# Router logits of the expert layer moved from split hi/lo products to full fp32 matmuls, one column tile per K chunk, with a new transposed fp32 copy of the activations

A Trainium2 kernel in raw Bass, reviewed for correctness before it was run.

## The reference

~~~python
import numpy as np
import jax
import jax.numpy as jnp
def _softmax(x, axis=-1):
    return jax.nn.softmax(x, axis=axis)
def _gelu(x):
    return jax.nn.gelu(x, approximate=True)
def _silu(x):
    return jax.nn.silu(x)
def _sigmoid(x):
    return jax.nn.sigmoid(x)
def _layernorm(x, axis=-1, eps=1e-05):
    m = jnp.mean(x, axis=axis, keepdims=True)
    v = jnp.var(x, axis=axis, keepdims=True)
    return (x - m) / jnp.sqrt(v + eps)
def _scatter_add(tgt, idx, src, axis=0):
    return tgt.at[idx].add(src)
def _segment_sum(src, seg, n):
    return jax.ops.segment_sum(src, seg, n)
kernel_name = 'mk_gnn_ffn_d1_gnn_r32_635c2d'
def setup_inputs(seed: int=0):
    np.random.seed(seed)
    _w = jnp.asarray
    def _rec_inputs():
        import jax
        import jax.numpy as jnp
        _gk = jax.random.key(seed)
        x = -8.776e-05 + 1 * jax.random.normal(jax.random.fold_in(_gk, 1), (10000, 512), jnp.float32)
        src = jax.random.randint(jax.random.fold_in(_gk, 2), (5000,), 0, 10000, jnp.int32)
        dst = jax.random.randint(jax.random.fold_in(_gk, 3), (5000,), 0, 10000, jnp.int32)
        _o = jnp.argsort(dst, stable=True)
        src = src[_o]
        dst = dst[_o]
        edge_type_2 = jax.random.randint(jax.random.fold_in(_gk, 12), (5000,), 0, 2, jnp.int32)
        return (x, src, dst, edge_type_2)
    x, src, dst, edge_type_2 = _rec_inputs()
    def _L0_gnn_setup():
        import jax, jax.numpy as jnp
        import numpy as np
        NUM_RELATIONS = 2
        NUM_BASES = 30
        HIDDEN = 512
        N_NODES = 10000
        N_EDGES = 5000
        def rgcn_gate_layer(x, row, col, edge_type, basis, att, gate_w, root, bias):
            H = x.shape[1]
            w = jnp.einsum('rb,bio->rio', att, basis)
            x_j = x[col]
            msgs = []
            for r in range(NUM_RELATIONS):
                gate = jax.nn.sigmoid(x_j @ gate_w[r, :, 0])
                msgs.append(gate[:, None] * x_j @ w[r])
            msg = jnp.where((edge_type == 0)[:, None], msgs[0], msgs[1])
            agg = jax.ops.segment_sum(msg, row, num_segments=x.shape[0])
            return agg + x @ root + bias
        key = jax.random.key(seed)
        ks = jax.random.split(key, 16)
        H, R, B = (HIDDEN, NUM_RELATIONS, NUM_BASES)
        bound = 1.0 / np.sqrt(B * H)
        u = lambda k, shape: jax.random.uniform(k, shape, jnp.float32, -bound, bound)
        inp = {'x': jax.random.normal(ks[0], (N_NODES, H), jnp.float32), 'edge_index': jax.random.randint(ks[1], (2, N_EDGES), 0, N_NODES, jnp.int32), 'edge_type': jax.random.randint(ks[2], (N_EDGES,), 0, R, jnp.int32), 'basis1': u(ks[3], (B, H, H)), 'att1': u(ks[4], (R, B)), 'gate_w1': u(ks[5], (R, H, 1)), 'root1': u(ks[6], (H, H)), 'bias1': u(ks[7], (H,)), 'basis2': u(ks[8], (B, H, H)), 'att2': u(ks[9], (R, B)), 'gate_w2': u(ks[10], (R, H, 1)), 'root2': u(ks[11], (H, H)), 'bias2': u(ks[12], (H,))}
        return inp
    _L0_gnn_all = _L0_gnn_setup()
    _L0_gnn_in = {k: v for k, v in _L0_gnn_all.items() if k in ('basis1', 'att1', 'gate_w1', 'root1', 'bias1', 'basis2', 'att2', 'gate_w2', 'root2', 'bias2')}
    del _L0_gnn_all
    def _L0_ffn_setup():
        import jax, jax.numpy as jnp
        import numpy as np
        B, S, D, F, E, NS, K = (2, 64, 512, 64, 8, 2, 2)
        key = jax.random.key(seed)
        ks = jax.random.split(key, 6)
        scale = 0.02
        def p(k, shape):
            return jax.random.normal(k, shape, jnp.float32) * scale
        return {'x': jax.random.normal(ks[0], (B, S, D), jnp.float32), 'gate_w': p(ks[1], (E, D)), 'gate_b': jnp.zeros((E,), jnp.float32), 'sw1': p(ks[2], (NS, F, D)), 'sb1': jnp.zeros((NS, F), jnp.float32), 'sw2': p(ks[3], (NS, D, F)), 'sb2': jnp.zeros((NS, D), jnp.float32), 'rw1': p(ks[4], (E, F, D)), 'rb1': jnp.zeros((E, F), jnp.float32), 'rw2': p(ks[5], (E, D, F)), 'rb2': jnp.zeros((E, D), jnp.float32)}
    _L0_ffn_all = _L0_ffn_setup()
    _L0_ffn_in = {k: v for k, v in _L0_ffn_all.items() if k in ('gate_w', 'gate_b', 'sw1', 'sb1', 'sw2', 'sb2', 'rw1', 'rb1', 'rw2', 'rb2')}
    del _L0_ffn_all
    return {'x': x, 'src': src, 'dst': dst, 'edge_type_2': edge_type_2, 'L0_gnn_basis1': _L0_gnn_in['basis1'], 'L0_gnn_att1': _L0_gnn_in['att1'], 'L0_gnn_gate_w1': _L0_gnn_in['gate_w1'], 'L0_gnn_root1': _L0_gnn_in['root1'], 'L0_gnn_bias1': _L0_gnn_in['bias1'], 'L0_gnn_basis2': _L0_gnn_in['basis2'], 'L0_gnn_att2': _L0_gnn_in['att2'], 'L0_gnn_gate_w2': _L0_gnn_in['gate_w2'], 'L0_gnn_root2': _L0_gnn_in['root2'], 'L0_gnn_bias2': _L0_gnn_in['bias2'], 'L0_ffn_gate_w': _L0_ffn_in['gate_w'], 'L0_ffn_gate_b': _L0_ffn_in['gate_b'], 'L0_ffn_sw1': _L0_ffn_in['sw1'], 'L0_ffn_sb1': _L0_ffn_in['sb1'], 'L0_ffn_sw2': _L0_ffn_in['sw2'], 'L0_ffn_sb2': _L0_ffn_in['sb2'], 'L0_ffn_rw1': _L0_ffn_in['rw1'], 'L0_ffn_rb1': _L0_ffn_in['rb1'], 'L0_ffn_rw2': _L0_ffn_in['rw2'], 'L0_ffn_rb2': _L0_ffn_in['rb2']}
def reference(x, src, dst, edge_type_2, L0_gnn_basis1, L0_gnn_att1, L0_gnn_gate_w1, L0_gnn_root1, L0_gnn_bias1, L0_gnn_basis2, L0_gnn_att2, L0_gnn_gate_w2, L0_gnn_root2, L0_gnn_bias2, L0_ffn_gate_w, L0_ffn_gate_b, L0_ffn_sw1, L0_ffn_sb1, L0_ffn_sw2, L0_ffn_sb2, L0_ffn_rw1, L0_ffn_rb1, L0_ffn_rw2, L0_ffn_rb2):
    import jax
    import jax.numpy as jnp
    def _L0_gnn_ref(x, edge_index, edge_type, basis1, att1, gate_w1, root1, bias1, basis2, att2, gate_w2, root2, bias2):
        import jax, jax.numpy as jnp
        import numpy as np
        NUM_RELATIONS = 2
        NUM_BASES = 30
        HIDDEN = 512
        N_NODES = 10000
        N_EDGES = 5000
        def rgcn_gate_layer(x, row, col, edge_type, basis, att, gate_w, root, bias):
            H = x.shape[1]
            w = jnp.einsum('rb,bio->rio', att, basis)
            x_j = x[col]
            msgs = []
            for r in range(NUM_RELATIONS):
                gate = jax.nn.sigmoid(x_j @ gate_w[r, :, 0])
                msgs.append(gate[:, None] * x_j @ w[r])
            msg = jnp.where((edge_type == 0)[:, None], msgs[0], msgs[1])
            agg = jax.ops.segment_sum(msg, row, num_segments=x.shape[0])
            return agg + x @ root + bias
        row, col = (edge_index[0], edge_index[1])
        h = jax.nn.relu(rgcn_gate_layer(x, row, col, edge_type, basis1, att1, gate_w1, root1, bias1))
        out = rgcn_gate_layer(h, row, col, edge_type, basis2, att2, gate_w2, root2, bias2)
        return out
    def _L0_ffn_ref(x, gate_w, gate_b, sw1, sb1, sw2, sb2, rw1, rb1, rw2, rb2):
        import jax, jax.numpy as jnp
        import numpy as np
        B, S, D, F, E, NS, K = (2, 64, 512, 64, 8, 2, 2)
        b, s, d = x.shape
        t = x.reshape(-1, d)
        T = t.shape[0]
        hs = jax.nn.gelu(jnp.einsum('td,nfd->ntf', t, sw1) + sb1[:, None, :], approximate=False)
        shared = jnp.einsum('ntf,ndf->td', hs, sw2) + sb2.sum(axis=0)
        logits = t @ gate_w.T + gate_b
        probs = jax.nn.softmax(logits, axis=-1)
        top_v, top_i = jax.lax.top_k(probs, K)
        cw = jnp.zeros_like(probs).at[jnp.arange(T)[:, None], top_i].add(top_v)
        hr = jax.nn.gelu(jnp.einsum('td,efd->etf', t, rw1) + rb1[:, None, :], approximate=False)
        oe = jnp.einsum('etf,edf->etd', hr, rw2) + rb2[:, None, :]
        routed = jnp.einsum('etd,te->td', oe, cw)
        return (shared + routed).reshape(b, s, d)
    edge_index = jnp.stack([src, dst])
    x = x + _L0_gnn_ref(_layernorm(x, axis=-1), edge_index, edge_type_2, L0_gnn_basis1, L0_gnn_att1, L0_gnn_gate_w1, L0_gnn_root1, L0_gnn_bias1, L0_gnn_basis2, L0_gnn_att2, L0_gnn_gate_w2, L0_gnn_root2, L0_gnn_bias2)
    x = x + _L0_ffn_ref(_layernorm(x, axis=-1)[None], L0_ffn_gate_w, L0_ffn_gate_b, L0_ffn_sw1, L0_ffn_sb1, L0_ffn_sw2, L0_ffn_sb2, L0_ffn_rw1, L0_ffn_rb1, L0_ffn_rw2, L0_ffn_rb2)[0]
    return x
_drawn_inputs = setup_inputs
def setup_inputs(seed=0):
    import zlib
    import numpy as np
    out = dict(_drawn_inputs(seed))
    spreads = {'L0_ffn_gate_b': (0.0, 0.59),
     'L0_ffn_sb1': (0.0, 0.676),
     'L0_ffn_sb2': (0.0, 0.1),
     'L0_ffn_rb1': (0.0, 0.8),
     'L0_ffn_rb2': (0.0, 0.281)}
    factors = {'L0_gnn_basis1': 8.0,
     'L0_gnn_att1': 8.0,
     'L0_gnn_gate_w1': 26.628,
     'L0_gnn_root1': 8.0,
     'L0_gnn_bias1': 8.0,
     'L0_gnn_basis2': 8.0,
     'L0_gnn_att2': 8.0,
     'L0_gnn_gate_w2': 38.203,
     'L0_gnn_root2': 7.123,
     'L0_gnn_bias2': 8.0,
     'L0_ffn_rw1': 4.964,
     'L0_ffn_rw2': 4.666}
    for name, (base, spread) in spreads.items():
        noise = np.random.default_rng([zlib.crc32(name.encode()), seed]).standard_normal(out[name].shape)
        drawn = base * np.exp(spread * noise) if base else spread * noise
        out[name] = jnp.asarray(drawn.astype(out[name].dtype))
    for name, factor in factors.items():
        out[name] = (out[name] * factor).astype(out[name].dtype)
    return out
~~~

## The kernel before

This version passed the check below.

Parts that the change does not touch are left out, as marked.

~~~python
from contextlib import ExitStack
import concourse.bass as bass
from concourse import mybir
F32 = mybir.dt.float32
F32R = mybir.dt.float32r
I32 = mybir.dt.int32
I16 = mybir.dt.int16
ALU = mybir.AluOpType
ACT = mybir.ActivationFunctionType
AX_X = mybir.AxisListType.X
P = 128
EPS = 1e-5
class Pos:
    def __init__(self, k, i=None, step=0):
        self.k, self.i, self.step = k, i, step
    def __add__(self, n):
        return Pos(self.k + n, self.i, self.step)
    def times(self, a, b=0):
        c = a * self.k + b
        return c if self.i is None else self.i * (a * self.step) + c
    def div(self, n):
        assert self.step % n == 0
# ... lines 23 to 29 left out
def gnn_moe_kernel(nc, x, src, dst, etype, basis, att, gate_w, root, bias,
                   moe_gate_wT, moe_gate_b, w1T, sb1, rb1, w2T, sb2, rb2, out):
    N, H = x.shape
    E = src.shape[0]
    KC = H // P
    QT = 4
    NB = basis[0].shape[0]
    R = att[0].shape[0]
    NE = rb1.shape[0]
    FH = w1T.shape[1]
    FC = FH // P
    NT = N // P + 1
    TAIL = N - P
    NG = NT // 2
    assert N % P and NT == 2 * NG + 1 and NT % 8 == 7
    PW = 2 * P
    NPAIR = (E + R * (PW - 1)) // PW
    ET = 2 * NPAIR
    assert NPAIR % 2 == 1
    ER, EC = 125, E // 125
    ISUB = 120 // NB
    BP = NB * ISUB
    BMAIN = BP // 16 * 16
    CS = P // 4
    EARLY = 28
    TURN_AT, REPEATS_AT, W_SPLIT_AT = 34, 42, [68, 64]
    LEADS = {19: -4, 15: -3, 11: -2, 0: -1}
    TRASH = N
    NQ = N // (4 * P) + 1
    QLAST = 3
    LATE, LATE2 = 5, 11
    NA, NC = NT - LATE, NT - LATE2
# ... lines 62 to 64 left out
    SA, SB, SL, SC, SD, SE = "A", "B", "late A", "C", "D", "late C"
    FORMED = [0, 2]
    y1 = nc.dram_tensor("y1", (N + PW, H), F32, kind="Internal").ap()
    z = nc.dram_tensor("z", (N + PW, H), F32, kind="Internal").ap()
    records = nc.dram_tensor("records", (P * ET + P * EC, 2), I32, kind="Internal").ap()
    src_rows = nc.dram_tensor("src_rows", (ET, P), I16, kind="Internal").ap()
    w_dram = [nc.dram_tensor(f"w_dram{l}", (R * ISUB, P, H), F32, kind="Internal").ap() for l in range(2)]
    ctx = ExitStack()
    with ctx:
        base = nc.sbuf_base + (-nc.sbuf_base) % 64
        top = [base]
        def place(name, shape, dt=F32, at=None):
            size = 2 if dt == I16 else 4
            for n in shape[1:]:
# ... lines 79 to 126 left out
        fill_rec = sb("fill_rec", [P, ET, 2], I32)
        zeros = sb("zeros", [P, H])
        gw = sb("gw", [P, KC, NE])
        gbias = sb("gbias", [P, NE])
        b1 = sb("b1", [P, FC])
# ... lines 132 to 137 left out
        common = top[0]
        w1h, e1 = place("w1h", [P, KC, FH], F32R, at=common)
        w1l, e2 = place("w1l", [P, KC, FH], F32R, at=e1)
        w2l, e3 = place("w2l", [P, FC, H], F32R, at=e2)
        w2h, e4 = place("w2h", [P, FC, H], F32R, at=e3)
        stage_w1, _ = place("stage_w1", [P, KC, FH], at=e1)
        stage_w2, _ = place("stage_w2", [P, FC, H], at=e2)
        root1h, a1 = place("root1h", [P, KC, H], F32R, at=common)
        root1l, a2 = place("root1l", [P, KC, H], F32R, at=a1)
        basis_t, a3 = place("basis_t", [BP, 2, 4, H], at=a2)
        wevac, a4 = place("wevac", [P, 2, 2, H], at=a3)
        th_b, a5 = place("th_b", [P, 2, H], F32R, at=a3)
        tl_b, a6 = place("tl_b", [P, 2, H], F32R, at=a5)
        assert a6 <= a4 and e3 <= a3 <= e4
        late = max(e4, a4)
# ... lines 153 to 157 left out
        row_src = sb("row_src", [P, ET * P], I16)
        stage0, s1 = place("stage0", [P, KC, H], at=m_at)
        assert s1 <= top[0]
        late_out, _ = place("late_out", [P, 2, H], at=m_at)
        xy_at = top[0]
        xin = sb("xin", [P, 4, 2, H])
        yout_at = top[0]
        yout = sb("yout", [P, 2, 2, H])
        xn_at = top[0]
        xn_a = sb("xn_a", [P, 2, H])
        th_a, tl_a = sb("th", [P, 2, H], F32R), sb("tl", [P, 2, H], F32R)
        xe_at = top[0]
        gx = sb("gx", [P, 6, H])
        xn_e = sb("xn_e", [P, 4, H])
        eh_at = top[0]
        eh, el = sb("eh", [P, 2, H], F32R), sb("el", [P, 2, H], F32R)
        same_at = top[0]
        same = sb("same", [P, 2, 2, PW], F32R)
        msg = sb("msg", [P, 4, H])
        stage1, s2 = place("stage1", [P, KC, H], at=xe_at)
        assert s2 <= top[0]
        scratch_at = top[0]
        scratch = sb("scratch", [P, H])
        assert top[0] <= nc.sbuf_usable_end, (top[0], nc.sbuf_usable_end)
        th, tl = (th_a, th_b), (tl_a, tl_b)
        xr, f1 = place("xr", [P, 2, QT, H], at=xe_at)
        cwt, f2 = place("cwt", [P, 2, QT * P], F32R, at=f1)
        tn, f3 = place("tn", [P, QT, H], at=eh_at)
        zr, f4 = place("zr", [P, 4, QT, H], at=root2_end)
        tth, f5 = place("tth", [P, 2, KC, QT * P], F32R, at=late)
        ttl, f6 = place("ttl", [P, 2, KC, QT * P], F32R, at=xy_at)
        gel, f7 = place("gel", [P, 2, QT * P], at=yout_at)
        gsc, f8 = place("gsc", [P, 2, QT * P], at=f7)
        gth, f9 = place("gth", [P, FC, QT * P], F32R, at=m_at)
        gtl, f10 = place("gtl", [P, FC, QT * P], F32R, at=xn_at)
        lgt, f11 = place("lgt", [P, QT * P], at=f10)
        assert f2 <= eh_at and f3 <= same_at and f4 <= m_at and f5 <= root2_end
        assert f6 <= yout_at and f8 <= xn_at and f9 <= xy_at and f11 <= xe_at
        top[0] = same_at
        gwp = sb("gwp", [P, KC, P], F32R)
        lgs = sb("lgs", [P, QT, NE])
        qbn = sb("qbn", [P, 2, QT, 6])
        qmv = sb("qmv", [P, 2, QT, 2])
        qrstd = sb("qrstd", [P, 2, QT])
        qnmr = sb("qnmr", [P, 2, QT])
        lg = sb("lg", [P, QT, NE])
        lg2 = sb("lg2", [P, QT, NE])
        mx = sb("mx", [P, QT])
        ex = sb("ex", [P, QT, NE])
        sm = sb("sm", [P, QT])
        rc = sb("rc", [P, QT])
        pr = sb("pr", [P, QT, NE])
        mx8 = sb("mx8", [P, QT, 8])
        topv = sb("topv", [P, QT, 8])
        rest = sb("rest", [P, QT, NE])
        cw = sb("cw", [P, QT, NE])
        cwh = sb("cwh", [P, QT, NE], F32R)
        cw3 = sb("cw3", [P, QT, 4, P // 4])
        assert top[0] <= scratch_at, (top[0], scratch_at)
        bank = [ctx.enter_context(nc.psum_tensor(f"bank{i}", [P, 512], F32)) for i in range(8)]
        tpb, outb, wb, cnt = bank[0:2], bank[2:4], bank[4:6], bank[6]
        downb = [*wb, *tpb]
        spreadb = [bank[7], *wb, cnt]
        def sem(name):
            return ctx.enter_context(nc.semaphore(name))
# ... lines 223 to 278 left out
        s_dup = sem("repeats_counted")
        s_qbn = sem("group_moments")
        s_qag = sem("group_mean_and_variance")
        s_qrs = sem("group_rstd")
        s_rt = sem("router_step")
        s_stw = sem("expert_weights_loaded")
        s_ewh = sem("expert_weights_hi")
        s_ewl = sem("expert_weights_lo")
        s_sm2 = sem("moe_small_loaded")
        s_qs = sem("moe_small_made")
        s_zin = [sem(f"z_loaded{i}") for i in range(4)]
        s_xr = [sem(f"x_loaded{i}") for i in range(2)]
        s_zx = sem("z_plus_x")
        s_zadd = [sem(f"z_added{i}") for i in range(4)]
        s_qst = sem("group_stats")
        s_qn = sem("group_normalised")
        s_qtp = sem("group_transposed")
        s_qth = sem("group_hi")
        s_qtl = sem("group_lo")
        s_up = sem("up_done")
        s_ge = sem("gelu_done")
        s_bc = sem("weight_spread")
        s_gs = sem("weighted")
        s_gh = sem("hidden_hi")
        s_gl = sem("hidden_lo")
        s_lg = sem("logits_done")
        s_lgt = sem("logits_evacuated")
        s_lgx = sem("logits_by_token")
        s_l2 = sem("logits_shifted")
        s_ex = sem("exp_done")
        s_cw3 = sem("weights_known")
        s_cwt = sem("weights_transposed")
        s_ct = sem("weights_ready")
        s_dn = sem("down_done")
        s_oe = sem("out_written")
        s_ost = [sem(f"out_stored{i}") for i in range(4)]
        def wait_apart(eng, sem, value):
# ... lines 316 to 323 left out
        START = {SA: A0, SB: B0, SL: L0 - NA, SC: C0, SD: D0, SE: E0 - NC}
        NODES_BEFORE = {SA: 0, SL: 0, SC: NT, SE: NT}
        PAIRS_BEFORE = {SB: 0, SD: NPAIR}
        LAYER = {SA: 0, SB: 0, SL: 0, SC: 1, SD: 1, SE: 1}
        LAST = {SA: NA - 1, SC: NC - 1}
        STORES = [[(n // 2 + 1 - i) // 2 for i in range(2)] for n in (NA, NC)]
# ... lines 330 to 375 left out
        LATE_DMAS = (LATE + 1) // 2
# ... lines 377 to 400 left out
        def walk_groups(eng, group):
# ... lines 402 to 406 left out
            for q in range(NQ - 4, NQ):
                group(Pos(q))
        def tiles_of(q):
            return QLAST if q.i is None and q.k == NQ - 1 else QT
        def missing(q):
            return q.i is None and q.k >= NQ
        FIRST = 3
# ... lines 414 to 420 left out
        def z_added(eng, q):
            if q.i is None and q.k < FIRST:
                eng.wait_ge(s_zx, q.k + 1)
            else:
                wait(eng, s_zadd[q.mod(4)], q.div(4).times(16, 16 if q.mod(4) == 3 else 0))
        block = ctx.enter_context(nc.Block())
        @block.sync
        def _(sp):
# ... lines 429 to 496 left out
            def zero_late_rows(layer):
                for table, r in zero_rows[layer]:
                    n = min(P, N + PW - r)
                    sp.dma_start(table[r:r + n, :], zeros[0:n, :]).then_inc(s_zero_rows, 16)
            def flush_stores(phase):
                store_pair(phase, Pos(LAST[phase] // 2))
# ... lines 503 to 521 left out
            zero_late_rows(0)
            sp.dma_start(gw[:], moe_gate_wT.rearrange("(k p) e -> p k e", p=P)).then_inc(s_sm2, 16)
            sp.dma_start(gbias[:], moe_gate_b.rearrange("(a e) -> a e", a=1).to_broadcast([P, NE])).then_inc(s_sm2, 16)
            sp.dma_start(b1[:, 0:1], sb1.rearrange("n (f a) -> (n f) a", a=1)).then_inc(s_sm2, 16)
# ... lines 526 to 543 left out
            def load_group(table, q):
                if missing(q):
                    return
                wait(sp, s_ost[q.mod(4)], q.div(4).times(16))
                sp.dma_start(zr[:, q.mod(4), 0:tiles_of(q), :], q_rows(table, q)).then_inc(s_zin[q.mod(4)], 16)
            def load_x(q):
                wait(sp, s_zx, q.times(1, -1))
                sp.dma_start(xr[:, q.mod(2), :, :], q_rows(x, q)).then_inc(s_xr[q.mod(2)], 16)
            def store_group(q):
# ... lines 553 to 577 left out
        def _(pool):
            pool.memset(ident[:], 0.0).then_inc(s_pool, 1)
            pool.memset(ones[:], 1.0).then_inc(s_pool, 1)
            pool.memset(zeros[:], 0.0).then_inc(s_pool, 1)
            pool.memset(fill_rec[:], 0).then_inc(s_pool, 1)
            pool.iota(e_iota[:], [[1, EC]], base=0, channel_multiplier=EC,
                      allow_small_or_imprecise_dtypes=True).then_inc(s_pool, 1)
            pool.iota(t_iota[:], [[1, NPAIR + 1]], base=0, channel_multiplier=0,
                      allow_small_or_imprecise_dtypes=True).then_inc(s_pool, 1)
            pool.iota(trash_f[:].rearrange("p (u j) -> p u j", j=2), [[0, NPAIR], [P, 2]], base=TRASH, channel_multiplier=1,
                      allow_small_or_imprecise_dtypes=True).then_inc(s_pool, 1)
            pool.memset(lo_row[:], 1.0).then_inc(s_pool, 1)
            pool.memset(minus_half[:], -0.5)
# ... lines 591 to 743 left out
            def add_x(q):
                pool.wait_ge(s_zin[q.k], 16)
                pool.wait_ge(s_xr[q.k % 2], 16 * (q.k // 2 + 1))
                zq = zr[:, q.k, :, :]
                pool.tensor_tensor(zq, zq, xr[:, q.k % 2, :, :], ALU.add).then_inc(s_zx, 1)
            def add_z(q):
                wait(pool, s_zin[q.mod(4)], q.div(4).times(16, 16))
                pool.dma_start(zr[:, q.mod(4), 0:tiles_of(q), :], q_rows(z, q),
                               accum_op=ALU.add).then_inc(s_zadd[q.mod(4)], 16)
            for g in LATE2_PAIRS[:3]:
                add_late2(g)
            pool.wait_ge(s_zx, 1)
            add_x(Pos(1))
            for g in LATE2_PAIRS[3:]:
# ... lines 758 to 768 left out
        def _(act):
            act.wait_ge(s_root[0], 16)
            act.activation(root1h[:], stage0[:], ACT.Copy).then_inc(s_rooth, 1)
            def norm(st):
                par, j = st.gg.mod(4), st.t.mod(2)
# ... lines 774 to 780 left out
            def hi(st):
# ... lines 782 to 784 left out
                f = ACT.Relu if st.layer else ACT.Copy
                act.activation(th_a[:, s, :], tpb[s][:], f).then_inc(s_hi, 1)
            def edge_hi(pr):
                for b in range(2):
                    wait(act, s_tp, pr.T + b + 1)
                    wait(act, s_mm, pr.T - 2)
                    act.activation(th[pr.own][:, b, :], tpb[(pr.T + b) % 2][:], ACT.Copy).then_inc(s_hi, 1)
            def edge_xn(pr):
                for e in (pr.e, pr.e + 1):
# ... lines 794 to 804 left out
            def edge_gated(pr):
# ... lines 806 to 811 left out
                for j in range(2):
                    act.activation(eh[:, j, :], xn_e[:, s + j, :], ACT.Copy, scale=gate[:, s + j:s + j + 1]).then_inc(s_eh, 1)
            def message(pr, j):
                e = pr.e + j
                wait(act, s_mm, pr.T + j + 1)
                wait(act, s_scat[j], 16 * (pr.U - 1))
                act.activation(msg[:, e % 4, :], outb[(pr.T + j) % 2][:], ACT.Copy).then_inc(s_msg, 1)
            def w_evac(c):
                u = c.div(2)
                wait(act, s_w, c.times(1, 1))
                if c.mod(2) == 0:
                    wait(act, s_wst[u.mod(2)], u.div(2).times(64))
                act.activation(wevac[:, u.mod(2), c.mod(2), :], wb[c.mod(2)][:], ACT.Copy).then_inc(s_wv, 1)
            def w_hi(layer, m):
                act.wait_ge(s_wl, 32 * (layer + 1))
                act.activation(wrh[:, m, :], wrl[:, m, :].bitcast(F32), ACT.Copy).then_inc(s_wh, 1)
            def expert_hi(n):
                act.wait_ge(s_stw, 32)
                o, i = (w1h, stage_w1) if n < FC else (w2h, stage_w2)
                m = slice(512 * (n % FC), 512 * (n % FC) + 512)
                o, i = (t[:].rearrange("p k f -> p (k f)")[:, m] for t in (o, i))
                act.activation(o, i, ACT.Copy).then_inc(s_ewh, 1)
            def pair_step(phase, u):
                a1, a2, a3 = (pair_at(phase, u + n) for n in (1, 2, 3))
# ... lines 836 to 847 left out
            def step(st):
# ... lines 849 to 859 left out
                if st.t.i is None:
                    if st.phase == SA and st.t.k == 1:
                        act.wait_ge(s_root[1], 16)
                        act.activation(root2h[:], stage1[:], ACT.Copy).then_inc(s_rooth, 1)
                    if 0 <= st.t.k - W_SPLIT_AT[st.layer] < R * ISUB // 2:
                        for m in range(2):
# ... lines 866 to 885 left out
            for u in range(NPAIR):
                pair_step(SD, u)
            hi(late2_steps[0])
            message(Pair(SD, NPAIR - 1), 1)
            def q_norm(q):
                n = tiles_of(q)
                wait(act, s_qst, q.times(1, 1))
                wait(act, s_qtp, q.times(KC))
                for j in range(n):
                    act.activation(tn[:, j, :], zr[:, q.mod(4), j, :], ACT.Identity,
                                   bias=qnmr[:, q.mod(2), j:j + 1],
                                   scale=qrstd[:, q.mod(2), j:j + 1]).then_inc(s_qn, 1)
            def q_hi(q, k):
                n = tiles_of(q)
                wait(act, s_qtp, q.times(KC, k + 1))
                if k == 0:
                    wait(act, s_dn, q.times(QT, -QT))
                act.activation(tth[:, q.mod(2), k, 0:n * P], tpb[k % 2][:, 0:n * P], ACT.Copy).then_inc(s_qth, 1)
            def gelu(q, c):
                n = tiles_of(q) * P
                u = 5 * q.k + c
                wait(act, s_up, q.times(FC, c + 1))
                wait(act, s_gl, q.times(FC, c - 1))
                act.activation(gel[:, u % 2, 0:n], outb[u % 2][:, 0:n], ACT.Gelu,
                               bias=b1[:, c:c + 1]).then_inc(s_ge, 1)
            def g_hi(q, c):
                n = tiles_of(q) * P
                if c == 0:
                    wait(act, s_ge, q.times(FC, 1))
                    wait(act, s_dn, q.times(QT))
                    source = gel[:, (5 * q.k) % 2, 0:n]
                else:
                    wait(act, s_gs, q.times(NE // 2, c))
                    source = gsc[:, (c - 1) % 2, 0:n]
                act.activation(gth[:, c, 0:n], source, ACT.Copy).then_inc(s_gh, 1)
            def q_exp(q):
                n = tiles_of(q)
                wait(act, s_l2, q.times(1, 1))
                act.activation(ex[:, 0:n, :], lg2[:, 0:n, :], ACT.Exp).then_inc(s_ex, 1)
            def q_logits(q):
                n = tiles_of(q) * P
                wait(act, s_lg, q.times(1, 1))
                act.activation(lgt[:, 0:n], bank[7][:, 0:n], ACT.Copy).then_inc(s_lgt, 1)
            def q_weights(q):
                n = tiles_of(q) * P
                wait(act, s_cwt, q.times(1, 1))
                act.activation(cwt[:, q.mod(2), 0:n], bank[7][:, 0:n], ACT.Copy).then_inc(s_ct, 1)
            def group(q):
                nxt = q + 1
# ... lines 935 to 969 left out
        def _(pe):
            def product(out_ap, hi_t, lo_t, hi_m, lo_m, ks, start=True, stop=True):
                ks = list(ks)
                for k in ks:
# ... lines 974 to 980 left out
            pe.matmul(cnt[0:ER, 0:1], before[0:ER, 0:ER], e_scan[:, EC - 1:EC], start=True, stop=True)
            pe.matmul(cnt[:, 1:2], ones[0:ER, :], e_scan[:, EC - 1:EC], start=True, stop=True).then_inc(s_cnt, 1)
            def transpose(st):
                s = st.T.mod(2)
# ... lines 985 to 1032 left out
            def w_rows(c, layer):
                wait(pe, s_bin[c.mod(2)], c.div(2).times(32, 32))
                wait(pe, s_wv, c.times(1, -1))
                for j in range(4):
                    ins = pe.matmul(wb[c.mod(2)][32 * j:32 * j + 32, :], att_block[layer][:], basis_t[:, c.mod(2), j, :],
                                    start=True, stop=True, tile_position=(0, 32 * j))
                ins.then_inc(s_w, 1)
            def step(st):
                a1 = later(st, 1)
                lead = lead_in(st)
                if st.phase == SA and st.t.i is None and st.t.k == TURN_AT:
                    pe.wait_ge(s_slots, 2)
                    pe.transpose(bank[7][0:ET, 0:P], src_slot[:], ident[:]).then_inc(s_turned, 1)
                if a1:
                    transpose(a1)
# ... lines 1048 to 1073 left out
            transpose(Step(SC, Pos(0)))
            walk(pe, SC, step)
            for u in range(NPAIR):
                pair_step(SD, u)
            transpose(late2_steps[0])
            for st in late2_steps:
                if not is_tail(st):
                    transpose(Step(SE, st.t + 1))
                multiply(st)
            scattered(pe, 1)
            pe.wait_ge(s_y, 2 * NT)
            pe.wait_ge(s_ewl, 2 * FC)
            pe.wait_ge(s_qs, 1)
            def q_transpose(q, k):
                n = tiles_of(q)
                if k == 0:
                    wait(pe, s_qn, q.times(QT, n))
                wait(pe, s_qtl, q.times(KC, k - 1))
                if k < 2:
                    wait(pe, s_oe, q.times(QT, k - 1 - QT))
                for j in range(n):
                    ins = pe.transpose(tpb[k % 2][:, j * P:(j + 1) * P], tn[:, j, k * P:(k + 1) * P], ident[:])
                ins.then_inc(s_qtp, 1)
            def up(q, c):
                n = tiles_of(q) * P
                u = 5 * q.k + c
                if c == 0:
                    wait(pe, s_qtl, q.times(KC, KC))
                wait(pe, s_ge, q.times(FC, c - 1))
                s = q.mod(2)
                product(outb[u % 2][:, 0:n], lambda k: w1h[:, k, c * P:(c + 1) * P], lambda k: w1l[:, k, c * P:(c + 1) * P],
                        lambda k: tth[:, s, k, 0:n], lambda k: ttl[:, s, k, 0:n], range(KC)).then_inc(s_up, 1)
            def spread(q):
                n = tiles_of(q) * P
                wait(pe, s_ct, q.times(1, 1))
                wait(pe, s_gs, q.times(NE // 2))
                wait(pe, s_oe, q.times(QT, 2 - QT))
                for r in range(4):
                    rows = slice(32 * r, 32 * r + 32)
                    ins = pe.matmul(spreadb[r][:, 0:n], sel[rows, 2 * r:2 * r + 2, :].rearrange("p e f -> p (e f)"),
                                    cwt[rows, q.mod(2), 0:n], start=True, stop=True)
                ins.then_inc(s_bc, 1)
            def logits(q):
                wait(pe, s_qtl, q.times(KC, KC))
                wait(pe, s_ct, q.times(1))
                wait(pe, s_gs, q.times(NE // 2, 1 - NE // 2))
                n, s = tiles_of(q) * P, q.mod(2)
                for k in range(KC):
                    for part, t in enumerate((tth, ttl)):
                        ins = pe.matmul(bank[7][:, 0:n], gwp[:, k, :], t[:, s, k, 0:n],
                                        start=k + part == 0, stop=k + part == KC)
                ins.then_inc(s_lg, 1)
            def logits_by_token(q):
                wait(pe, s_lgt, q.times(1, 1))
                for j in range(tiles_of(q)):
                    ins = pe.transpose(bank[7][:, j * P:(j + 1) * P], lgt[:, j * P:(j + 1) * P], ident[:])
                ins.then_inc(s_lgx, 1)
            def transpose_weights(q):
                wait(pe, s_cw3, q.times(1, 1))
                for j in range(tiles_of(q)):
                    ins = pe.transpose(bank[7][:, j * P:(j + 1) * P],
                                       cw3[:, j, :, :].rearrange("p r c -> p (r c)"), ident[:])
                ins.then_inc(s_cwt, 1)
            def biases(q):
                wait(pe, s_oe, q.times(QT))
                wait(pe, s_gs, q.times(NE // 2, 3))
                for j in range(tiles_of(q)):
                    rows = slice(32 * j, 32 * j + 32)
                    pe.matmul(downb[j][:], cwt[rows, q.mod(2), j * P:(j + 1) * P], b2r[rows, :], start=True, stop=False)
            def down(q, j):
                o = downb[j][:]
# ... lines 1145 to 1150 left out
            def group(q):
# ... lines 1152 to 1161 left out
                biases(q)
                for j in range(tiles_of(q)):
                    down(q, j)
                    if j == 0 and not missing(nxt):
# ... lines 1166 to 1178 left out
        def _(dve):
            chained = [0]
            def link(ins):
                chained[0] += 1
                ins.then_inc(s_chain, 1)
                dve.wait_ge(s_chain, chained[0])
            dve.wait_ge(s_edges, 48)
            dve.wait_ge(s_const, 1)
            link(dve.tensor_scalar(e_zero[:], e_type[:], 0, None, ALU.is_equal))
            dve.tensor_tensor_scan(e_scan[:], ones[0:ER, 0:EC], e_zero[:], 0.0, ALU.mult, ALU.add).then_inc(s_cnt, 1)
            dve.tensor_copy(e_rec[0:ER, :, 0], e_src[:])
            link(dve.tensor_copy(e_rec[0:ER, :, 1], e_dst[:]))
            dve.wait_ge(s_cnt, 2)
            dve.tensor_copy(n_colf[0:ER, 0:1], cnt[0:ER, 0:1])
            link(dve.tensor_copy(n_colf[:, 1:2], cnt[:, 1:2]))
            link(dve.tensor_copy(n_col[:, 0:1], n_colf[:, 1:2]))
            link(dve.tensor_scalar(n_col[:, 1:2], n_col[:, 0:1], PW - 1, None, ALU.add))
            link(dve.tensor_scalar(n_col[:, 2:3], n_col[:, 1:2], 8, None, ALU.logical_shift_right))
            link(dve.tensor_copy(n_colf[:, 2:3], n_col[:, 2:3]))
# ... lines 1198 to 1237 left out
            def edge_turned_lo(pr):
                for b in range(2):
                    wait(dve, s_hi, pr.T + b + 1)
                    dve.tensor_tensor(tl[pr.own][:, b, :], tpb[(pr.T + b) % 2][:], th[pr.own][:, b, :].bitcast(F32),
                                      ALU.subtract).then_inc(s_lo, 1)
            def y_out(st):
                wait(dve, s_mm, st.T.times(1, 1))
# ... lines 1245 to 1286 left out
            def edge_lo(pr):
                for j in range(2):
                    s = pr.two + j
                    dve.wait_ge(s_eh, pr.e + j + 1)
                    dve.scalar_tensor_tensor(out=el[:, j, :], in0=xn_e[:, s, :], scalar=gate[:, s:s + 1],
                                             in1=eh[:, j, :].bitcast(F32), op0=ALU.mult, op1=ALU.subtract).then_inc(s_el, 1)
            def edge_same(pr):
                if pr.U > 1:
# ... lines 1295 to 1300 left out
            def w_lo(layer, m):
                dve.wait_ge(s_wh, R * ISUB * layer + m + 1)
                dve.tensor_tensor(wrl[:, m, :], wrl[:, m, :].bitcast(F32), wrh[:, m, :].bitcast(F32),
                                  ALU.subtract).then_inc(s_wlo, 1)
            def expert_lo(n):
                dve.wait_ge(s_ewh, n + 1)
                o, i, h = (w1l, stage_w1, w1h) if n < FC else (w2l, stage_w2, w2h)
                m = slice(512 * (n % FC), 512 * (n % FC) + 512)
                o, i, h = (t[:].rearrange("p k f -> p (k f)")[:, m] for t in (o, i, h))
                dve.tensor_tensor(o, i, h.bitcast(F32), ALU.subtract).then_inc(s_ewl, 1)
            def find_repeats(first, count):
                for t in range(first, first + count):
# ... lines 1313 to 1343 left out
            def step(st):
# ... lines 1345 to 1356 left out
                if st.t.i is None:
                    if st.phase == SA and st.t.k == 1:
                        dve.wait_ge(s_rooth, 2)
                        dve.tensor_tensor(root2l[:], stage1[:], root2h[:].bitcast(F32), ALU.subtract).then_inc(s_rootl, 1)
                    if st.phase == SA and st.t.k == TURN_AT + 1:
                        dve.wait_ge(s_turned, 1)
                        dve.tensor_copy(src_row16[:], bank[7][0:ET, 0:P]).then_inc(s_row16, 1)
                    if st.phase == SA and st.t.k == REPEATS_AT:
                        dve.wait_ge(s_srcb, 16)
# ... lines 1366 to 1376 left out
            dve.wait_ge(s_rooth, 1)
            dve.tensor_tensor(root1l[:], stage0[:], root1h[:].bitcast(F32), ALU.subtract).then_inc(s_rootl, 1)
            for t in range(2, 4):
                pair_stats(Step(SA, Pos(t)))
# ... lines 1381 to 1385 left out
            for st in late_steps:
                if not is_tail(st):
                    lo(Step(SL, st.t + 1))
                y_out(st)
            lo(Step(SC, Pos(0)))
            walk(dve, SC, step)
            for u in range(NPAIR):
                pair_step(SD, u)
            def bias_rows():
                dve.wait_ge(s_sm2, 16 * (2 + FC + 6 + 9))
                link(dve.tensor_copy(b2r[:], b2[:]))
                link(dve.tensor_tensor(b2lo[:], b2[:], b2r[:].bitcast(F32), ALU.subtract))
                link(dve.tensor_tensor(b2lo[:], b2lo[:], b2r[:].bitcast(F32), ALU.subtract))
                link(dve.scalar_tensor_tensor(out=b2r[:], in0=b2lo[:], scalar=lo_row[:, 0:1], in1=b2r[:].bitcast(F32),
                                              op0=ALU.mult, op1=ALU.add))
            def router_tiles():
                scattered(dve, 1)
                dve.memset(topv[:], -1.0)
                for k in range(KC):
                    dve.tensor_copy(gwp[:, k, :], zeros[:, 0:P])
                link(dve.tensor_copy(cw3[:].rearrange("p j r c -> p (j r c)"), zeros[:]))
                link(dve.tensor_copy(gwp[:, :, 0:NE], gw[:]))
                dve.tensor_tensor(gwp[:, :, NE:2 * NE], gw[:], gwp[:, :, 0:NE].bitcast(F32), ALU.subtract)
                for i in range(2):
                    ins = dve.memset(cw3[:, :, :, i * NR2 + NE:(i + 1) * NR2], 1.0)
                ins.then_inc(s_qs, 1)
                dve.wait_ge(s_qs, 1)
            def q_stats(q, js, done):
                s = q.mod(2)
                for j in js:
                    if j == 0:
                        z_added(dve, q)
                    dve.bn_stats(qbn[:, s, j, :], zr[:, q.mod(4), j, :]).then_inc(s_qbn, 1)
                if done:
                    n = tiles_of(q)
                    wait_apart(dve, s_qbn, q.times(QT, n))
                    for j in range(n):
                        dve.bn_aggr(qmv[:, s, j, :], qbn[:, s, j, :]).then_inc(s_qag, 1)
            def q_lo(q, k):
                n, s = tiles_of(q) * P, q.mod(2)
                wait(dve, s_qth, q.times(KC, k + 1))
                dve.tensor_tensor(ttl[:, s, k, 0:n], tpb[k % 2][:, 0:n], tth[:, s, k, 0:n].bitcast(F32),
                                  ALU.subtract).then_inc(s_qtl, 1)
            def weigh(q, c):
                n = tiles_of(q) * P
                wait(dve, s_ge, q.times(FC, c + 1))
                if c == 1:
                    wait(dve, s_bc, q.times(1, 1))
                dve.tensor_tensor(gsc[:, (c - 1) % 2, 0:n], gel[:, (5 * q.k + c) % 2, 0:n], spreadb[c - 1][:, 0:n],
                                  ALU.mult).then_inc(s_gs, 1)
            def g_lo(q, c):
                n = tiles_of(q) * P
                wait(dve, s_gh, q.times(FC, c + 1))
                source = gel[:, (5 * q.k) % 2, 0:n] if c == 0 else gsc[:, (c - 1) % 2, 0:n]
                dve.tensor_tensor(gtl[:, c, 0:n], source, gth[:, c, 0:n].bitcast(F32), ALU.subtract).then_inc(s_gl, 1)
            def steps(q, total):
                done = [0]
                def chain(ins, last=False):
                    done[0] += 1
                    ins.then_inc(s_rt, 1)
                    wait_apart(dve, s_rt, q.times(total, done[0]))
                return chain, done
            ROUTER = 14
            def route_a(q, chain):
                n = tiles_of(q)
                wait(dve, s_lgx, q.times(1, 1))
                parts = bank[7][:, 0:n * P].rearrange("p (j k e) -> p j e k", k=P // NE, e=NE)[:, :, :, 0:2]
                chain(dve.tensor_reduce(lgs[:, 0:n, :], parts, AX_X, ALU.add))
                chain(dve.tensor_tensor(lg[:, 0:n, :], lgs[:, 0:n, :],
                                        gbias[:].rearrange("p (a e) -> p a e", a=1).to_broadcast([P, n, NE]), ALU.add))
                chain(dve.tensor_reduce(mx[:, 0:n], lg[:, 0:n, :], AX_X, ALU.max))
                wait(dve, s_ex, q.times(1))
                dve.tensor_tensor(lg2[:, 0:n, :], lg[:, 0:n, :],
                                  mx[:, 0:n].rearrange("p (j a) -> p j a", a=1).to_broadcast([P, n, NE]),
                                  ALU.subtract).then_inc(s_l2, 1)
            def route_b(q, chain):
                n = tiles_of(q)
                wait(dve, s_ex, q.times(1, 1))
                chain(dve.tensor_reduce(sm[:, 0:n], ex[:, 0:n, :], AX_X, ALU.add))
                chain(dve.reciprocal(rc[:, 0:n], sm[:, 0:n]))
                chain(dve.tensor_tensor(pr[:, 0:n, :], ex[:, 0:n, :],
                                        rc[:, 0:n].rearrange("p (j a) -> p j a", a=1).to_broadcast([P, n, NE]), ALU.mult))
                for j in range(n):
                    ins = dve.max(mx8[:, j, :], pr[:, j, :])
                chain(ins)
# ... lines 1471 to 1473 left out
                chain(ins)
                chain(dve.tensor_tensor(cw[:, 0:n, :], pr[:, 0:n, :], rest[:, 0:n, :], ALU.subtract))
                chain(dve.tensor_copy(cwh[:, 0:n, :], cw[:, 0:n, :]))
                wait(dve, s_cwt, q.times(1))
# ... lines 1478 to 1480 left out
                chain(dve.tensor_copy(cw3[:, 0:n, :, NR2:NR2 + NE], high))
                chain(dve.tensor_tensor(cw3[:, 0:n, :, 2 * NR2:2 * NR2 + NE], full, high, ALU.subtract))
                dve.sem_inc(s_cw3, 1)
            def q_out(q, j):
# ... lines 1485 to 1487 left out
            def group(q):
                nxt, nn = q + 1, q + 2
                for c in range(FC):
# ... lines 1491 to 1496 left out
                    if c:
                        g_lo(q, c)
                    if not missing(nn) and c < tiles_of(nn):
                        q_stats(nn, [c], c == tiles_of(nn) - 1)
                chain, _ = steps(nxt, ROUTER)
                if not missing(nxt):
                    route_a(nxt, chain)
                q_out(q, 0)
                if not missing(nxt):
                    route_b(nxt, chain)
                for j in range(1, tiles_of(q)):
                    q_out(q, j)
            def add_first():
                dve.wait_ge(s_xr[0], 16)
                dve.wait_ge(s_zin[0], 16)
                for j in range(QT):
                    ins = dve.tensor_tensor(zr[:, 0, j, :], zr[:, 0, j, :], xr[:, 0, j, :], ALU.add)
                ins.then_inc(s_zx, 1)
            lo(late2_steps[0])
            for i, st in enumerate(late2_steps):
                if not is_tail(st):
                    lo(Step(SE, st.t + 1))
# ... lines 1519 to 1537 left out
def kernel(**inputs):
# ... lines 1539 to 1553 left out
    for name, a in laid.items():
        a = _np.ascontiguousarray(a)
        arrays["in_" + name] = a
        ap[name] = nc.dram_tensor("in_" + name, a.shape, _mybir.dt.from_np(a.dtype), kind="ExternalInput").ap()
    out = nc.dram_tensor("out", f["x"].shape, _mybir.dt.from_np(f["x"].dtype), kind="ExternalOutput").ap()
# ... lines 1559 to 1566 left out
~~~

## The change

The router logits were formed from the hi and lo halves of the transposed activations against a hi/lo gate weight, eight matmuls per group into one bank. The new version keeps a plain fp32 copy `tfull` of the transposed group, written by the Scalar engine beside the hi half, and multiplies it by an fp32 gate weight only 32 columns wide. Each of the four K chunks gets its own 32-column tile of the array and its own quadrant of `bank[7]`, and the sum over chunks moves into the Vector engine's existing reduction. `tfull` borrows the second `xr` slot, which is free once the first groups have had x added, and `gwp` shrinks to a quarter of its size.

~~~diff
--- before.py
+++ after.py
@@ -180,8 +180,9 @@
         scratch = sb("scratch", [P, H])
         assert top[0] <= nc.sbuf_usable_end, (top[0], nc.sbuf_usable_end)
         th, tl = (th_a, th_b), (tl_a, tl_b)
         xr, f1 = place("xr", [P, 2, QT, H], at=xe_at)
+        tfull, _ = place("tfull", [P, KC, QT * P], at=xe_at + 4 * QT * H)
         cwt, f2 = place("cwt", [P, 2, QT * P], F32R, at=f1)
         tn, f3 = place("tn", [P, QT, H], at=eh_at)
         zr, f4 = place("zr", [P, 4, QT, H], at=root2_end)
         tth, f5 = place("tth", [P, 2, KC, QT * P], F32R, at=late)
@@ -193,9 +194,9 @@
         lgt, f11 = place("lgt", [P, QT * P], at=f10)
         assert f2 <= eh_at and f3 <= same_at and f4 <= m_at and f5 <= root2_end
         assert f6 <= yout_at and f8 <= xn_at and f9 <= xy_at and f11 <= xe_at
         top[0] = same_at
-        gwp = sb("gwp", [P, KC, P], F32R)
+        gwp = sb("gwp", [P, KC, 32])
         lgs = sb("lgs", [P, QT, NE])
         qbn = sb("qbn", [P, 2, QT, 6])
         qmv = sb("qmv", [P, 2, QT, 2])
         qrstd = sb("qrstd", [P, 2, QT])
@@ -293,8 +294,9 @@
         s_qst = sem("group_stats")
         s_qn = sem("group_normalised")
         s_qtp = sem("group_transposed")
         s_qth = sem("group_hi")
+        s_qtf = sem("group_full")
         s_qtl = sem("group_lo")
         s_up = sem("up_done")
         s_ge = sem("gelu_done")
         s_bc = sem("weight_spread")
@@ -900,8 +902,12 @@
                 wait(act, s_qtp, q.times(KC, k + 1))
                 if k == 0:
                     wait(act, s_dn, q.times(QT, -QT))
                 act.activation(tth[:, q.mod(2), k, 0:n * P], tpb[k % 2][:, 0:n * P], ACT.Copy).then_inc(s_qth, 1)
+                if k == 0:
+                    act.wait_ge(s_zx, 2)
+                    wait(act, s_lg, q.times(1))
+                act.activation(tfull[:, k, 0:n * P], tpb[k % 2][:, 0:n * P], ACT.Copy).then_inc(s_qtf, 1)
             def gelu(q, c):
                 n = tiles_of(q) * P
                 u = 5 * q.k + c
                 wait(act, s_up, q.times(FC, c + 1))
@@ -1088,8 +1094,9 @@
                 n = tiles_of(q)
                 if k == 0:
                     wait(pe, s_qn, q.times(QT, n))
                 wait(pe, s_qtl, q.times(KC, k - 1))
+                wait(pe, s_qtf, q.times(KC, k - 1))
                 if k < 2:
                     wait(pe, s_oe, q.times(QT, k - 1 - QT))
                 for j in range(n):
                     ins = pe.transpose(tpb[k % 2][:, j * P:(j + 1) * P], tn[:, j, k * P:(k + 1) * P], ident[:])
@@ -1116,13 +1123,12 @@
             def logits(q):
                 wait(pe, s_qtl, q.times(KC, KC))
                 wait(pe, s_ct, q.times(1))
                 wait(pe, s_gs, q.times(NE // 2, 1 - NE // 2))
-                n, s = tiles_of(q) * P, q.mod(2)
+                n = tiles_of(q) * P
                 for k in range(KC):
-                    for part, t in enumerate((tth, ttl)):
-                        ins = pe.matmul(bank[7][:, 0:n], gwp[:, k, :], t[:, s, k, 0:n],
-                                        start=k + part == 0, stop=k + part == KC)
+                    ins = pe.matmul(bank[7][32 * k:32 * k + 32, 0:n], gwp[:, k, :], tfull[:, k, 0:n],
+                                    start=True, stop=True, tile_position=(0, 32 * k))
                 ins.then_inc(s_lg, 1)
             def logits_by_token(q):
                 wait(pe, s_lgt, q.times(1, 1))
                 for j in range(tiles_of(q)):
@@ -1400,13 +1406,11 @@
                                               op0=ALU.mult, op1=ALU.add))
             def router_tiles():
                 scattered(dve, 1)
                 dve.memset(topv[:], -1.0)
-                for k in range(KC):
-                    dve.tensor_copy(gwp[:, k, :], zeros[:, 0:P])
+                dve.memset(gwp[:, :, NE:32], 0.0)
                 link(dve.tensor_copy(cw3[:].rearrange("p j r c -> p (j r c)"), zeros[:]))
-                link(dve.tensor_copy(gwp[:, :, 0:NE], gw[:]))
-                dve.tensor_tensor(gwp[:, :, NE:2 * NE], gw[:], gwp[:, :, 0:NE].bitcast(F32), ALU.subtract)
+                dve.tensor_copy(gwp[:, :, 0:NE], gw[:])
                 for i in range(2):
                     ins = dve.memset(cw3[:, :, :, i * NR2 + NE:(i + 1) * NR2], 1.0)
                 ins.then_inc(s_qs, 1)
                 dve.wait_ge(s_qs, 1)
@@ -1448,9 +1452,9 @@
             ROUTER = 14
             def route_a(q, chain):
                 n = tiles_of(q)
                 wait(dve, s_lgx, q.times(1, 1))
-                parts = bank[7][:, 0:n * P].rearrange("p (j k e) -> p j e k", k=P // NE, e=NE)[:, :, :, 0:2]
+                parts = bank[7][:, 0:n * P].rearrange("p (j k e) -> p j e k", k=KC, e=32)[:, :, 0:NE, :]
                 chain(dve.tensor_reduce(lgs[:, 0:n, :], parts, AX_X, ALU.add))
                 chain(dve.tensor_tensor(lg[:, 0:n, :], lgs[:, 0:n, :],
                                         gbias[:].rearrange("p (a e) -> p a e", a=1).to_broadcast([P, n, NE]), ALU.add))
                 chain(dve.tensor_reduce(mx[:, 0:n], lg[:, 0:n, :], AX_X, ALU.max))
~~~

## The check

The check is the build for the chip, then a run in the instruction-level simulator with its race detector on. The run must end, and the outputs must be finite and agree with the reference within bounds. The ways it can end:

A. it passes
B. a data race: two accesses to the same memory (SBUF, PSUM or DRAM) that nothing orders, a PSUM bank conflict among them
C. a semaphore race: a wait that different increments can meet, or an increment or clear that is not ordered with a wait and can change what the wait sees
D. deadlock or hang: instructions wait on each other for ever, whether the build finds the cycle, the simulator stops, or the run times out
E. NaN or inf turns up in an output or on the way
F. wrong values: finite, but they differ from the reference by more than the check allows
G. a read of memory that was never written or still holds another tile's data, or an access out of bounds
H. the build refuses the kernel: no space, an operand or instruction that the hardware rules do not allow, or a check of the builder such as low-precision accumulation
I. the chip stops the program with an error

## The review, before the run

**`tpb[k % 2]`: two readers at once.** This place deserves the least trust.
- For each chunk, ACT reads the bank into `tth` and increments `s_qth`. It then reads the same bank again: `act.activation(tfull[:, k, 0:n * P], tpb[k % 2][:, 0:n * P], ACT.Copy).then_inc(s_qtf, 1)`.
- DVE's `q_lo` waits only for `wait(dve, s_qth, q.times(KC, k + 1))` and then reads `tpb[k % 2][:, 0:n]`. The increment that releases DVE comes just before ACT's second read.
- For k = 1..3 ACT waits for nothing in between. At n = 512 ACT needs roughly (172+512)/1.2 ≈ 570 ns and DVE roughly (120+512)/0.96 ≈ 660 ns, so the two overlap almost fully.
- The Trainium skill's page on PSUM counts two engines in one bank and quadrant as a collision, a ScalarE read against a VectorE read included.
- The old code had one ACT read, then one DVE read, chained by `s_qth`. Another hi/lo split shown, `edge_turned_lo`, keeps that order through `s_hi`. Here neither `q_lo` waits for `s_qtf` nor ACT for `s_qtl`.

**`tfull` from ACT to PE.**
- `logits` now reads `tfull[:, k, 0:n]` but still waits only for `s_qtl`, `s_ct` and `s_gs`. The only waits on `s_qtf` are in `q_transpose`, at `q.times(KC, k - 1)`.
- For group 0, the k = 3 transpose needs `s_qtf` ≥ 2. `logits` needs `s_qtl` ≥ 4, which gives `s_qth` ≥ 4, so `tth[3]` is done, and by ACT order `tfull[0..2]` too.
- `tfull[:, 3]` is issued after that increment and nothing shown covers it. For group 0 the `s_ct` and `s_gs` thresholds are 0 and −3, so they add nothing.
- In later groups a gelu wait might order it by chance, depending on ACT's order in the elided lines.

**`tpb` from ACT to the down products.** `biases` reuses `tpb` through `downb[2:4]` after `s_oe` and `s_gs`. Neither names `s_qtf`. It is safe only if ACT's gelu of chunk 3 follows the last `tfull` read.

**Checked and found safe**
- Transposes into `tpb`: `q_transpose` waits for both `s_qtl` and `s_qtf` at KC·q+k−1, which covers the previous chunk of that parity, and for k < 2 also for `s_oe`, which covers the down products in that bank.
- `tfull` address: `xe_at + 4 * QT * H` is 8192 bytes in, exactly `xr[:, 1]`, and it ends at `f1` where `cwt` starts. `xr` serves groups 0 to 2; slot 1 is read only by `add_x(Pos(1))`, which brings `s_zx` to 2, the value ACT waits for.
- `tfull` reuse: `wait(act, s_lg, q.times(1))` holds group q's writes until group q−1's logits are done. That matmul belongs to an earlier group, so no cycle appears.
- `gwp`: the zero fill covers columns NE..31 and the copy covers 0..NE−1, which are disjoint. The later memset carrying `s_qs` follows both on DVE, and PE waits for `s_qs`.
- Shifted small tiles: they move down 1536 bytes, from 5744 bytes in all to about 4208. They still lie over `same` and the start of `msg[0]`. The last pair uses message slots 2 and 3, and `router_tiles` starts with `scattered(dve, 1)`.
- Matmul form: fp32, M = 32, N = 512, `tile_position=(0, 32 * k)` matches `w_rows`. Four `start=True` groups in four quadrants clear separate zero regions.
- Layout: after the token transpose, column 32k+e holds chunk k of expert e. `k=KC, e=32` with `[:, :, 0:NE, :]` sums over k. For the last group, 384 = 3·4·32.
- Numerics: full fp32 operands should be no worse than the split. Rows 8..31 of each quadrant are written as zeros, so nothing unwritten is read.
- Counts: `s_qtf` rises KC per group, 80 over 20 groups, matching its waits.

Chances: A 6%, B 86%, C 2%, D 2%, E 0%, F 1%, G 1%, H 2%, I 0%.

Forecast: B

## The result

The version failed with a data race.

~~~text
PsumBankConflict: PSUM bank conflict (core 0): DVE READ(bank0) and the earlier Activation READ(bank0) both use PSUM bank 0, partitions 0-31, and nothing orders them: the earlier instruction is Activation instruction #713 and engine DVE is only synchronized with Activation instructions through #712. Two engines may not access one 2048-byte PSUM bank within the same 32-partition quadrant at the same time, reads included and whether or not their bytes overlap (here partitions 0-127 on Activation and 0-127 on DVE): the bank is one single-ported RAM per partition and the hardware does not arbitrate. On trn2 the NEFF runs to completion and NRT reports TRAINIUM_NC_ERROR_TYPE_PSUM_COLLISION (NRT_EXEC_COMPLETED_WITH_ERR, code 1004), a colliding read can return corrupted data and a colliding Activation or DVE write is mostly dropped; measured for every pairing of a PE write, an Activation read or write and a DVE read or write in one block, clean across quadrants and across banks. Order the two with a semaphore wait, or put them on different banks. (neuron-cc's scheduler fences such pairs, in a pass concourse does not run; Tile serializes the accesses to each PSUM bank.)
Prior Instruction I-4480 : ACT Activation wait:S[z_plus_x]>=2 out=[dt.float32@tfull_135_set:[[2048, 128], [1, 512]]] in=[dt.float32@bank0_set:[[512, 128], [1, 512]], 0, 1, 0] func=ActivationFunctionType.Copy  update:S[group_full]++1
Current Instruction I-17177 : DVE TensorTensor wait:S[group_hi]>=1 out=[dt.float32r@ttl_140_set:[[4096, 128], [1, 512]]] in=[dt.float32@bank0_set:[[512, 128], [1, 512]], dt.float32@tth_139_set:[[4096, 128], [1, 512]]] op=AluOpType.subtract  update:S[group_lo]++1
~~~

## The repair

A later version passed the same check. Against the failing version:

~~~diff
--- before.py
+++ after.py
@@ -896,23 +896,24 @@
                 for j in range(n):
                     act.activation(tn[:, j, :], zr[:, q.mod(4), j, :], ACT.Identity,
                                    bias=qnmr[:, q.mod(2), j:j + 1],
                                    scale=qrstd[:, q.mod(2), j:j + 1]).then_inc(s_qn, 1)
             def q_hi(q, k):
                 n = tiles_of(q)
                 wait(act, s_qtp, q.times(KC, k + 1))
                 if k == 0:
                     wait(act, s_dn, q.times(QT, -QT))
-                act.activation(tth[:, q.mod(2), k, 0:n * P], tpb[k % 2][:, 0:n * P], ACT.Copy).then_inc(s_qth, 1)
-                if k == 0:
-                    act.wait_ge(s_zx, 2)
                     wait(act, s_lg, q.times(1))
+                    if q.i is None and q.k == 0:
+                        act.wait_ge(s_zx, 2)
                 act.activation(tfull[:, k, 0:n * P], tpb[k % 2][:, 0:n * P], ACT.Copy).then_inc(s_qtf, 1)
+                wait(act, s_qtf, q.times(KC, k + 1))
+                act.activation(tth[:, q.mod(2), k, 0:n * P], tfull[:, k, 0:n * P], ACT.Copy).then_inc(s_qth, 1)
             def gelu(q, c):
                 n = tiles_of(q) * P
                 u = 5 * q.k + c
                 wait(act, s_up, q.times(FC, c + 1))
                 wait(act, s_gl, q.times(FC, c - 1))
                 act.activation(gel[:, u % 2, 0:n], outb[u % 2][:, 0:n], ACT.Gelu,
                                bias=b1[:, c:c + 1]).then_inc(s_ge, 1)
             def g_hi(q, c):
                 n = tiles_of(q) * P
@@ -1088,19 +1089,18 @@
                 multiply(st)
             scattered(pe, 1)
             pe.wait_ge(s_y, 2 * NT)
             pe.wait_ge(s_ewl, 2 * FC)
             pe.wait_ge(s_qs, 1)
             def q_transpose(q, k):
                 n = tiles_of(q)
                 if k == 0:
                     wait(pe, s_qn, q.times(QT, n))
-                wait(pe, s_qtl, q.times(KC, k - 1))
                 wait(pe, s_qtf, q.times(KC, k - 1))
                 if k < 2:
                     wait(pe, s_oe, q.times(QT, k - 1 - QT))
                 for j in range(n):
                     ins = pe.transpose(tpb[k % 2][:, j * P:(j + 1) * P], tn[:, j, k * P:(k + 1) * P], ident[:])
                 ins.then_inc(s_qtp, 1)
             def up(q, c):
                 n = tiles_of(q) * P
                 u = 5 * q.k + c
@@ -1422,19 +1422,19 @@
                     dve.bn_stats(qbn[:, s, j, :], zr[:, q.mod(4), j, :]).then_inc(s_qbn, 1)
                 if done:
                     n = tiles_of(q)
                     wait_apart(dve, s_qbn, q.times(QT, n))
                     for j in range(n):
                         dve.bn_aggr(qmv[:, s, j, :], qbn[:, s, j, :]).then_inc(s_qag, 1)
             def q_lo(q, k):
                 n, s = tiles_of(q) * P, q.mod(2)
                 wait(dve, s_qth, q.times(KC, k + 1))
-                dve.tensor_tensor(ttl[:, s, k, 0:n], tpb[k % 2][:, 0:n], tth[:, s, k, 0:n].bitcast(F32),
+                dve.tensor_tensor(ttl[:, s, k, 0:n], tfull[:, k, 0:n], tth[:, s, k, 0:n].bitcast(F32),
                                   ALU.subtract).then_inc(s_qtl, 1)
             def weigh(q, c):
                 n = tiles_of(q) * P
                 wait(dve, s_ge, q.times(FC, c + 1))
                 if c == 1:
                     wait(dve, s_bc, q.times(1, 1))
                 dve.tensor_tensor(gsc[:, (c - 1) % 2, 0:n], gel[:, (5 * q.k + c) % 2, 0:n], spreadb[c - 1][:, 0:n],
                                   ALU.mult).then_inc(s_gs, 1)
             def g_lo(q, c):
~~~

## Which parts matter

Each of these was run through the same check:

- only the part of the repair at lines 905 to 910 (from `act.activation(tth[:, q.mod(2), k, 0:n * P], tpb[k % 2][:, 0:n * P], A`) of the failing version: passed the check
- only the part of the repair at lines 1097 to 1097 (from `wait(pe, s_qtl, q.times(KC, k - 1))`) of the failing version: failed with a data race, as before
- only the part of the repair at lines 1431 to 1431 (from `dve.tensor_tensor(ttl[:, s, k, 0:n], tpb[k % 2][:, 0:n], tth[:, s, k, `) of the failing version: failed with a data race ("RaceCondition: Single-core race (core 0) / READ(tfull_135) without proper synchronization with prior op WRITE(tfull_135) which is Activation instruction #713, but this READ is only synchronized with Activation instructions through #712. / Prior Instruction I-4480 : ACT Activation wait:S[z_plus_x]>=2 out=[dt.float32@tfull_135_set:[[2048, 128], [1, 512]]] in=[dt.float32@bank0_set:[[512, 128], [1, 512]], 0, 1, 0] func=ActivationFunctionType.Copy  update:S[group_full]++1")

## Why

The change added a second ACT read of a PSUM bank that DVE also reads, and only the first ACT read is ordered before DVE's. In `q_hi`, ACT runs `act.activation(tth[:, q.mod(2), k, 0:n * P], tpb[k % 2][:, 0:n * P], ACT.Copy).then_inc(s_qth, 1)`. It then reads the same bank again with `act.activation(tfull[:, k, 0:n * P], tpb[k % 2][:, 0:n * P], ACT.Copy).then_inc(s_qtf, 1)`.

DVE's `q_lo` has one wait, `wait(dve, s_qth, q.times(KC, k + 1))`, and then reads `tpb[k % 2][:, 0:n]`. The increment that satisfies this wait belongs to the first ACT read, so DVE is released while the second ACT read is still to come. Nothing makes DVE wait for `s_qtf`, and nothing makes ACT wait for `s_qtl` before its second read.

The message is this pair at its first trip. DVE waits `S[group_hi]>=1`. Since `q.times(KC, k + 1)` is 4q + k + 1, that is group 0, k = 0, whose bank is `tpb[0]`, bank 0. The ACT instruction carries `S[z_plus_x]>=2`, a wait the code places only at k == 0, and it writes `tfull`; it is #713. The `tth` copy just before it carries the increment DVE waited for, so it is the #712 up to which DVE is synchronized. The `s_zx` wait between the two ACT reads says nothing about DVE's read, so it does not help.

**The repair.** The part at lines 905 to 910 passed alone, so it is sufficient.
- ACT now reads the bank once, into `tfull`, waits on `s_qtf` for its own write, and makes `tth` from `tfull`.
- `s_qth` therefore rises only after ACT has left the bank, and DVE's old wait then covers its read of `tpb`. This is a cure: the order now exists.
- The same reordering puts every `tfull` write before `s_qth`. That also puts it before the `s_qtl` count that `logits` waits for.

**The other lines.**
- Line 1431 alone takes DVE off the bank but fails with a race on `tfull`. DVE then reads what #713 writes, still released by the too-early `s_qth`. The fault is the release point, for both places tried.
- Line 1097 alone failed as before. It drops PE's wait for DVE, which is not needed once DVE no longer reads `tpb`. Taking it together with 905 to 910 but without 1431 was not run; by the code, PE could then overwrite `tpb` under DVE's read.
- Inside 905 to 910, limiting the `s_zx` wait to group 0 and moving it and the `s_lg` wait was not run apart. By the code, the moved waits still guard the first write of `tfull`.

A smaller change that keeps both ACT reads would be for `q_lo` to wait also on `s_qtf` at the same count (not run).

**Not settled.** The message shows one finding. Whether `logits` reading `tfull[:, 3]` with no wait on `s_qtf` would also have been reported is not shown. Nor is it shown whether ACT's own wait on `s_qtf` in the repair is required by the checker.

## On a chip

It could do harm: the Trainium skill's page on PSUM says that a ScalarE read and a VectorE read overlapping in one bank and quadrant raise a collision, end with status 1004 and mostly return wrong data, and the tool message names the same status and says that a colliding read can return corrupted data. The code lets the two reads overlap, and for k = 1 to 3 ACT has no wait between its two reads; no chip run of this kernel is shown.

## The review in hindsight

The forecast and the cause were right. The deciding step was noting that "The increment that releases DVE comes just before ACT's second read" and then searching both engines for a wait that closes it: "neither `q_lo` waits for `s_qtf` nor ACT for `s_qtl`". Setting this against `edge_turned_lo` showed the order that another hi/lo split of the kernel keeps.

The timing argument leaned on "For k = 1..3 ACT waits for nothing in between", while the conflict reported is at k = 0 of group 0. There the intervening wait is on `s_zx`, which does not order ACT against DVE's `q_lo`; the review could have said outright that k = 0 is just as open.

Its second suspicion, `tfull[:, 3]` reaching `logits` without a wait on `s_qtf`, was neither confirmed nor refuted by the runs, although the repair closes it.

## What to carry to other kernels

When a second read of a PSUM bank is added after an instruction that already signals another engine, check what that signal now releases: it covers only work up to the instruction that carries it. Two reads by ScalarE and VectorE of one bank and quadrant need an order, even though neither writes. Moving the consumer to a buffer that the producer fills after that increment does not help while the consumer is released by the same early increment; check that the signal comes after the producer's last use has completed, as in the part that passed alone.
